# A change to a kernel

A Trainium2 kernel in Tile for eight cores. Each change is traced through the code before it is run; then its result is given, and at the end why.

## The inputs

From the reference program:

~~~python
kernel_name = 'mk_adj_resnorm_d2_adj_r2_051084'
~~~

The reference program's inputs, by name, type and shape, before any split over the cores:

~~~text
x: bfloat16 [128, 128, 512]
adj: bfloat16 [128, 128, 128]
L0_gnn_Wq: bfloat16 [512, 512]
L0_gnn_Wk: bfloat16 [512, 512]
L0_gnn_Wv: bfloat16 [512, 512]
L0_gnn_Wo: bfloat16 [512, 512]
L1_gnn_router_w: bfloat16 [512, 4]
L1_gnn_router_b: bfloat16 [4]
L1_gnn_expert_w: bfloat16 [4, 512, 512]
L1_gnn_bn_gamma: bfloat16 [4, 512]
L1_gnn_bn_beta: bfloat16 [4, 512]
~~~

## The kernel

This version passes the check below.

~~~python
from concourse import mybir
import concourse.bass as bass
from concourse.masks import make_identity
from concourse.libnrt import PhysicalAddress, logical_to_physical_core_id
from concourse.replica_groups import get_dma_mask_from_physical
F32 = mybir.dt.float32
BF = mybir.dt.bfloat16
I32 = mybir.dt.int32
ACT = mybir.ActivationFunctionType
OP = mybir.AluOpType
AX = mybir.AxisListType
NB = 16
G = 4
NH = 16
HD = 32
D = 512
N = 128
NCH = 8
W = NB // NCH
SCALE = D ** -0.5
GROUPS = [list(range(8))]
def input_shard_spec():
    c = ("core_a", "core_b", "hbm")
    return {"x": (c, None, None), "adj": (c, None, None)}
def kernel(tc, ins, outs):
    nc = tc.nc
    x_d, adj_d, out_d = ins["x"], ins["adj"], outs[0]
    with tc.sbuf_pool(name="per", bufs=1) as per:
        x1 = [per.tile([128, D], BF, name=f"x1_{b}") for b in range(NB)]
        ob = [per.tile([128, D], BF, name=f"ob_{b}") for b in range(NB)]
        ident = per.tile([128, 128], BF, name="ident")
        make_identity(nc, ident[:])
        idx_i = per.tile([128, NB], I32, name="idx_i")
        stat_sb = per.tile([8, 516], F32, name="stat_sb")
        gam = per.tile([128, 4, 4], BF, name="gam")
        bet = per.tile([128, 4, 4], BF, name="bet")
        phase1(tc, nc, ins, x1, ob, ident, idx_i, stat_sb, gam, bet)
        phase2(tc, nc, out_d, per, x1, ob, ident, idx_i, stat_sb, gam, bet)
def phase1(tc, nc, ins, x1, ob, ident, idx_i, stat_sb, gam, bet):
    x_d, adj_d = ins["x"], ins["adj"]
    with (
        tc.sbuf_pool(name="c1", bufs=1) as c1,
        tc.sbuf_pool(name="wk", bufs=2) as wk,
        tc.sbuf_pool(name="sm", bufs=4) as sm,
        tc.psum_pool(name="pw", bufs=7) as pw,
        tc.psum_pool(name="pst", bufs=1) as pst,
    ):
        xs = []
        adj = []
        wn = {}
        wT = {}
        for nm in ("Wq", "Wk", "Wv", "Wo"):
            wn[nm] = c1.tile([128, 4, D], BF, name=f"n{nm}")
            wT[nm] = c1.tile([128, 4, D], BF, name=f"t{nm}")
        ew = c1.tile([128, 4 * 4 * D], BF, name="ew")
        rw = c1.tile([128, 4, 4], BF, name="rw")
        rb = c1.tile([128, 4], BF, name="rb")
        rb4 = c1.tile([128, G, 4], F32, name="rb4")
        io4 = c1.tile([128, G, 4], F32, name="io4")
        mhalf = c1.tile([128, 1], F32, name="mhalf")
        o128 = c1.tile([128, 1], BF, name="o128")
        ohall = c1.tile([128, NB, 136], BF, name="ohall")
        ohf = c1.tile([128, NB, 4], F32, name="ohf")
        vt = [c1.tile([128, NH, HD + 1], BF, name=f"v{i}") for i in range(4)]
        adj_all = c1.tile([128, NB, N], BF, name="adj_all")
        def load_x(g):
            t = c1.tile([128, G, D], BF, name=f"x_{g}")
            sl = slice(g * G, g * G + G)
            if g == 0:
                for i in range(G):
                    nc.sync.dma_start(out=t[:, i, :], in_=x_d[i])
            else:
                nc.sync.dma_start(out=t[:], in_=x_d[sl].rearrange("b n d -> n b d"))
            nc.sync.dma_start(out=adj_all[:, sl, :], in_=adj_d[sl].rearrange("b n m -> n b m"))
            for i in range(G):
                xs.append(t[:, i, :])
                adj.append(adj_all[:, g * G + i, :])
        def load_w(nm, eng):
            eng.dma_start(out=wn[nm][:], in_=ins["L0_gnn_" + nm].rearrange("(c p) i -> p c i", p=128))
        load_w("Wq", nc.scalar)
        load_x(0)
        load_w("Wk", nc.scalar)
        load_w("Wv", nc.scalar)
        load_w("Wo", nc.scalar)
        load_x(1)
        with nc.allow_non_contiguous_dma("small parameter loads"):
            nc.sync.dma_start(out=rw[:], in_=ins["L1_gnn_router_w"].rearrange("(c p) e -> p c e", p=128))
            nc.sync.dma_start(out=rb[:], in_=ins["L1_gnn_router_b"][:].partition_broadcast(128))
        load_x(2)
        load_x(3)
        for e in range(4):
            nc.sync.dma_start(out=ew[:, e * 2048:(e + 1) * 2048].rearrange("p (c k) -> p c k", c=4),
                              in_=ins["L1_gnn_expert_w"][e].rearrange("(c p) k -> p c k", p=128))
        with nc.allow_non_contiguous_dma("small parameter loads"):
            for e in range(4):
                nc.sync.dma_start(out=gam[:, e, :], in_=ins["L1_gnn_bn_gamma"][e].rearrange("(c p) -> p c", p=128))
                nc.sync.dma_start(out=bet[:, e, :], in_=ins["L1_gnn_bn_beta"][e].rearrange("(c p) -> p c", p=128))
        nc.gpsimd.memset(mhalf[:], -0.5)
        nc.gpsimd.memset(o128[:], 1.0 / 128)
        nc.gpsimd.memset(ohall[:], 0.0)
        for v in vt:
            nc.gpsimd.memset(v[:, :, HD:HD + 1], 1.0)
        for g in range(G):
            for e in range(4):
                nc.gpsimd.memset(io4[:, g, e:e + 1], float(e - 4))
        nc.gpsimd.tensor_copy(rb4[:], rb[:].unsqueeze(1).to_broadcast([128, G, 4]))
        def transpose_w(nm):
            for ic in range(4):
                pt = pw.tile([128, D], BF, name="pt", tag="w")
                for oc in range(4):
                    nc.tensor.transpose(pt[:, oc * 128:(oc + 1) * 128], wn[nm][:, oc, ic * 128:(ic + 1) * 128], ident[:])
                nc.vector.tensor_copy(wT[nm][:, ic, :], pt[:])
        st = pst.tile([128, D], F32, name="st")
        aT = c1.tile([128, NB, N], BF, name="aT")
        rsall = c1.tile([128, NB, NH], F32, name="rsall")
        E = c1.tile([128, NB, N], BF, name="E")
        xaT, qT, kT, pt_, ot_, zT_ = {}, {}, {}, {}, {}, {}
        def xT(b):
            g, i = divmod(b, G)
            if i == 0:
                xaT[g] = wk.tile([128, 4, G * N], BF, name="xaT", bufs=3)
            pt = pw.tile([128, 5, N], BF, name="pt", tag="w")
            for c in range(4):
                nc.tensor.transpose(pt[:, c, :], xs[b][:, c * 128:(c + 1) * 128], ident[:])
            nc.tensor.transpose(pt[:, 4, :], adj[b], ident[:])
            nc.vector.tensor_copy(xaT[g][:, :, i * N:(i + 1) * N], pt[:, 0:4, :])
            nc.vector.tensor_copy(aT[:, b, :], pt[:, 4, :])
            nc.scalar.activation(E[:, b, :], aT[:, b, :], ACT.Exp, scale=2.0)
        def qk(g, c, which):
            dst, nm = ((qT, "Wq"), (kT, "Wk"))[which]
            if c == 0:
                dst[g] = wk.tile([128, 4, G * N], BF, name="qT" if which == 0 else "kT")
            pp = pw.tile([128, D], F32, name="pp", tag="w")
            for k in range(4):
                nc.tensor.matmul(pp[:], wT[nm][:, k, c * 128:(c + 1) * 128], xaT[g][:, k, :], start=(k == 0), stop=(k == 3))
            nc.scalar.copy(dst[g][:, c, :], pp[:])
        def vproj(b):
            g, i = divmod(b, G)
            v = vt[b % 4]
            pv = pw.tile([128, D], F32, name="pv", tag="w")
            for k in range(4):
                nc.tensor.matmul(pv[:], xaT[g][:, k, i * N:(i + 1) * N], wT["Wv"][:, k, :], start=(k == 0), stop=(k == 3))
            nc.scalar.copy(v[:, :, 0:HD], pv[:].rearrange("p (h d) -> p h d", h=NH))
        def scores(b):
            g, i = divmod(b, G)
            sl = slice(i * N, (i + 1) * N)
            s4 = [pw.tile([128, 4, N], F32, name=f"s{j}", tag="w") for j in range(4)]
            for c in range(4):
                for j in range(4):
                    pr = slice(32 * j, 32 * j + 32)
                    nc.tensor.matmul(s4[j][:, c, :], kT[g][pr, c, sl], qT[g][pr, c, sl], start=True, stop=True, skip_group_check=True)
            p = pt_[b] = wk.tile([128, NH, N], BF, name="p", bufs=3)
            for j in range(4):
                nc.scalar.activation(p[:, j * 4:j * 4 + 4, :], s4[j][:], ACT.Exp, scale=SCALE)
            for half in range(2):
                hs = slice(half * 8, half * 8 + 8)
                nc.vector.tensor_tensor(out=p[:, hs, :], in0=p[:, hs, :], in1=E[:, b, :].unsqueeze(1).to_broadcast([128, 8, N]), op=OP.mult)
        def pv(b):
            p, v = pt_[b], vt[b % 4]
            ot = ot_[b] = wk.tile([128, NH, HD], BF, name="ot")
            for hf in range(2):
                o = pw.tile([128, 8, HD + 1], F32, name="o", tag="w")
                for q in range(8):
                    h = hf * 8 + q
                    nc.tensor.matmul(o[:, q, :], p[:, (h % 4) * 4 + h // 4, :], v[:, h, :], start=True, stop=True, skip_group_check=True)
                rs = rsall[:, b, hf * 8:hf * 8 + 8].unsqueeze(2)
                nc.vector.reciprocal(rs, o[:, :, HD:HD + 1])
                nc.vector.tensor_tensor(out=ot[:, hf * 8:hf * 8 + 8, :], in0=o[:, :, 0:HD], in1=rs.to_broadcast([128, 8, HD]), op=OP.mult)
        def oTr(b):
            otf = ot_[b][:].rearrange("p h d -> p (h d)")
            po = pw.tile([128, 4, N], BF, name="po", tag="w")
            for c in range(4):
                nc.tensor.transpose(po[:, c, :], otf[:, c * 128:(c + 1) * 128], ident[:])
            oT = ot_[b] = wk.tile([128, 4, N], BF, name="oT")
            nc.vector.tensor_copy(oT[:], po[:])
        def wo_ln(b):
            oT = ot_[b]
            pa = pw.tile([128, D], F32, name="pa", tag="w")
            for c in range(4):
                nc.tensor.matmul(pa[:], oT[:, c, :], wT["Wo"][:, c, :], start=(c == 0), stop=(c == 3))
            h_ = wk.tile([128, D], F32, name="h_")
            nc.vector.tensor_tensor(out=h_[:], in0=pa[:], in1=xs[b], op=OP.add)
            bs = sm.tile([128, 6], F32, name="bs")
            nc.vector.bn_stats(bs[:], h_[:])
            mv = sm.tile([128, 2], F32, name="mv")
            nc.vector.bn_aggr(mv[:], bs[:])
            ve = sm.tile([128, 1], F32, name="ve")
            nc.gpsimd.tensor_scalar(out=ve[:], in0=mv[:, 1:2], scalar1=1e-5, scalar2=None, op0=OP.add)
            rstd = sm.tile([128, 1], F32, name="rstd")
            nc.gpsimd.tensor_tensor(out=rstd[:], in0=ve[:], in1=mhalf[:], op=OP.pow)
            nc.vector.tensor_scalar(out=x1[b][:], in0=h_[:], scalar1=mv[:, 0:1], scalar2=rstd[:], op0=OP.subtract, op1=OP.mult)
        def attn_safe(b):
            g, i = divmod(b, G)
            sl = slice(i * N, (i + 1) * N)
            v = vt[b % 4]
            ot = ot_[b] = wk.tile([128, NH, HD], BF, name="ot")
            a2 = wk.tile([128, N], F32, name="a2", bufs=1)
            nc.vector.tensor_scalar(out=a2[:], in0=adj[b], scalar1=2.0, scalar2=None, op0=OP.mult)
            for c in range(4):
                s4 = pw.tile([128, 4, N], F32, name="s4", tag="w")
                for j in range(4):
                    pr = slice(32 * j, 32 * j + 32)
                    nc.tensor.matmul(s4[:, j, :], qT[g][pr, c, sl], kT[g][pr, c, sl], start=True, stop=True, skip_group_check=True)
                lg = wk.tile([128, 4, N], F32, name="lg", bufs=1)
                nc.vector.scalar_tensor_tensor(out=lg[:], in0=s4[:], scalar=SCALE, in1=a2[:].unsqueeze(1).to_broadcast([128, 4, N]),
                                               op0=OP.mult, op1=OP.add)
                mx = sm.tile([128, 4, 1], F32, name="mx_s")
                mn = sm.tile([128, 4, 1], F32, name="mn_s")
                nc.vector.tensor_reduce(out=mx[:], in_=lg[:], axis=AX.X, op=OP.max)
                nc.vector.tensor_reduce(out=mn[:], in_=lg[:], axis=AX.X, op=OP.min)
                nc.vector.tensor_tensor(out=lg[:], in0=lg[:], in1=mx[:].to_broadcast([128, 4, N]), op=OP.subtract)
                nc.vector.tensor_tensor(out=mx[:], in0=mx[:], in1=mn[:], op=OP.subtract)
                nz = sm.tile([128, 4, 1], F32, name="nz_s")
                nc.vector.tensor_scalar(out=nz[:], in0=mn[:], scalar1=0.0, scalar2=None, op0=OP.not_equal)
                nc.vector.tensor_scalar(out=mx[:], in0=mx[:], scalar1=0.0, scalar2=None, op0=OP.not_equal)
                nc.vector.tensor_tensor(out=nz[:], in0=nz[:], in1=mx[:], op=OP.max)
                pe_ = wk.tile([128, 4, N], BF, name="pe_", bufs=1)
                nc.scalar.activation(pe_[:], lg[:], ACT.Exp)
                sr = sm.tile([128, 4, 1], F32, name="sr_s")
                nc.vector.tensor_reduce(out=sr[:], in_=pe_[:], axis=AX.X, op=OP.add)
                nc.vector.reciprocal(sr[:], sr[:])
                nc.vector.tensor_tensor(out=sr[:], in0=sr[:], in1=nz[:], op=OP.mult)
                pT = pw.tile([128, 4, N], BF, name="pT", tag="w")
                for j in range(4):
                    nc.tensor.transpose(pT[:, j, :], pe_[:, j, :], ident[:])
                ps = wk.tile([128, 4, N], BF, name="ps", bufs=1)
                nc.vector.tensor_copy(ps[:], pT[:])
                o = pw.tile([128, 4, HD + 1], F32, name="o_s", tag="w")
                for j in range(4):
                    nc.tensor.matmul(o[:, j, :], ps[:, j, :], v[:, c * 4 + j, :], start=True, stop=True, skip_group_check=True)
                nc.vector.tensor_tensor(out=ot[:, c * 4:c * 4 + 4, :], in0=o[:, :, 0:HD], in1=sr[:].to_broadcast([128, 4, HD]), op=OP.mult)
        def guard():
            bad = c1.tile([128, 2, NB * NH], F32, name="bad")
            rf = rsall[:].rearrange("p b h -> p (b h)")
            lo, hi = (1 - 1e-5) / 128, (1 + 1e-5) / 128
            nc.gpsimd.tensor_scalar(out=bad[:, 0, :], in0=rf, scalar1=2.0 ** -100, scalar2=2.0 ** 30, op0=OP.max, op1=OP.min)
            nc.gpsimd.tensor_scalar(out=bad[:, 1, :], in0=rf, scalar1=lo, scalar2=hi, op0=OP.max, op1=OP.min)
            nc.vector.tensor_tensor(out=bad[:, 0, :], in0=bad[:, 0, :], in1=rf, op=OP.not_equal)
            nc.vector.tensor_tensor(out=bad[:, 1, :], in0=bad[:, 1, :], in1=rf, op=OP.is_equal)
            b2 = sm.tile([128, 2], F32, name="b2")
            nc.vector.tensor_reduce(out=b2[:, 0:1], in_=bad[:], axis=AX.XY, op=OP.add)
            nc.vector.tensor_reduce(out=b2[:, 1:2], in_=amx[:], axis=AX.X, op=OP.max)
            nc.vector.tensor_scalar(out=b2[:, 1:2], in0=b2[:, 1:2], scalar1=13.5, scalar2=None, op0=OP.is_gt)
            nc.vector.tensor_tensor(out=b2[:, 0:1], in0=b2[:, 0:1], in1=b2[:, 1:2], op=OP.add)
            pf = pw.tile([1, 1], F32, name="pf", tag="w")
            nc.tensor.matmul(pf[:], b2[:, 0:1], o1f[:], start=True, stop=True)
            flag = c1.tile([1, 1], I32, name="flag")
            nc.vector.tensor_scalar(out=flag[:], in0=pf[:], scalar1=0.0, scalar2=None, op0=OP.not_equal)
            return flag
        amx = c1.tile([128, NB // G], F32, name="amx")
        o1f = c1.tile([128, 1], F32, name="o1f")
        nc.gpsimd.memset(o1f[:], 1.0)
        def guard_E(g):
            nc.vector.tensor_reduce(out=amx[:, g:g + 1], in_=aT[:, g * G:g * G + G, :].rearrange("p b n -> p (b n)"),
                                    axis=AX.X, op=OP.max, apply_absolute_value=True)
        R = 2
        def router(b0):
            pr = pw.tile([128, R, 8], F32, name="pr", tag="w")
            for i in range(R):
                for c in range(4):
                    nc.tensor.matmul(pr[:, i, c:c + 1], x1[b0 + i][:, c * 128:(c + 1) * 128], o128[:], start=True, stop=True, skip_group_check=True)
            xm = sm.tile([128, R, 4], F32, name="xm")
            nc.vector.tensor_copy(xm[:], pr[:, :, 0:4])
            xh = sm.tile([128, R, 4], BF, name="xh")
            nc.vector.tensor_copy(xh[:], xm[:])
            xl = sm.tile([128, R, 4], BF, name="xl")
            nc.vector.tensor_tensor(out=xl[:], in0=xm[:], in1=xh[:], op=OP.subtract)
            for i in range(R):
                for q, src in enumerate((xh, xl)):
                    for c in range(4):
                        nc.tensor.matmul(pr[:, i, 4:8], src[:, i, c:c + 1].to_broadcast([128, 128]), rw[:, c, :],
                                         start=(q == 0 and c == 0), stop=(q == 1 and c == 3), skip_group_check=True)
            sl = slice(b0, b0 + R)
            sc = sm.tile([128, R, 4], F32, name="sc")
            nc.vector.tensor_tensor(out=sc[:], in0=pr[:, :, 4:8], in1=rb4[:, 0:R, :], op=OP.add)
            mx = sm.tile([128, R, 1], F32, name="mx")
            nc.vector.tensor_reduce(out=mx[:], in_=sc[:], axis=AX.X, op=OP.max)
            eq = sm.tile([128, R, 4], F32, name="eq")
            nc.vector.tensor_tensor(out=eq[:], in0=sc[:], in1=mx[:].to_broadcast([128, R, 4]), op=OP.is_ge)
            nc.vector.tensor_tensor(out=eq[:], in0=eq[:], in1=io4[:, 0:R, :], op=OP.mult)
            am = sm.tile([128, R, 1], F32, name="am")
            nc.vector.tensor_reduce(out=am[:], in_=eq[:], axis=AX.X, op=OP.min)
            nc.vector.tensor_scalar(out=idx_i[:, sl], in0=am[:].rearrange("p g o -> p (g o)"), scalar1=4.0, scalar2=3.0, op0=OP.add, op1=OP.min)
            nc.vector.tensor_tensor(out=ohf[:, sl, :], in0=io4[:, 0:R, :], in1=am[:].to_broadcast([128, R, 4]), op=OP.is_equal)
            nc.vector.tensor_copy(ohall[:, sl, 4:8], ohf[:, sl, :])
        def zt(b):
            pz = pw.tile([128, 4, N], F32, name="pz", tag="w")
            for c in range(4):
                nc.tensor.matmul(pz[:, c, :], x1[b][:, c * 128:(c + 1) * 128], aT[:, b, :], start=True, stop=True, skip_group_check=True)
            zT_[b] = wk.tile([128, 4, N], BF, name="zT", bufs=6)
            nc.scalar.copy(zT_[b][:], pz[:])
        def moe(b):
            ev = nc.tensor.value_load(idx_i[0:1, b:b + 1], min_val=0, max_val=3)
            pu = pw.tile([128, D], F32, name="pu", tag="w")
            for c in range(4):
                nc.tensor.matmul(pu[:], zT_[b][:, c, :], ew[:, bass.ds(ev * 2048 + c * 512, 512)], start=(c == 0), stop=(c == 3))
            nc.scalar.copy(ob[b][:], pu[:])
            sq = sq_[b] = wk.tile([128, D], BF, name="sq", bufs=3)
            nc.scalar.activation(sq[:], ob[b][:], ACT.Square)
        sq_ = {}
        def stats(b):
            nc.tensor.matmul(st[:], ohall[:, b, 4:132], ob[b][:], start=(b == 0), stop=False, skip_group_check=True)
            nc.tensor.matmul(st[:], ohall[:, b, 0:128], sq_[b][:], start=False, stop=(b == NB - 1), skip_group_check=True)
        def finish():
            cnt = sm.tile([128, 4], F32, name="cnt")
            nc.vector.tensor_reduce(out=cnt[:], in_=ohf[:].rearrange("p b e -> p e b"), axis=AX.X, op=OP.add)
            nc.vector.tensor_copy(stat_sb[:, 512:516], cnt[0:8, :])
            nc.vector.tensor_copy(stat_sb[:, 0:512], st[0:8, :])
        for b in range(G):
            xT(b)
        transpose_w("Wq")
        for c in range(4):
            qk(0, c, 0)
        transpose_w("Wk")
        for c in range(4):
            qk(0, c, 1)
        transpose_w("Wv")
        vproj(0)
        transpose_w("Wo")
        for b in range(G, 2 * G):
            xT(b)
        def on(f, b, *a):
            if 0 <= b < NB:
                f(b, *a)
        LZ, LM = 3, 5
        for t in range(NB + LM + 2):
            g, i = divmod(t, G)
            on(scores, t)
            on(wo_ln, t - 2)
            if t < NB - G:
                qk(g + 1, i, 0)
            on(pv, t - 1)
            on(vproj, t + 1)
            on(xT, t + 2 * G)
            if t < NB - G:
                qk(g + 1, i, 1)
            if t >= LZ and (t - LZ) % R == R - 1 and t - LZ < NB:
                router(t - LZ - R + 1)
            on(zt, t - LZ)
            on(moe, t - LM)
            on(stats, t - LM - 1)
            on(oTr, t - 1)
            if i == G - 1 and g < NB // G:
                guard_E(g)
            if t == NB:
                flag = guard()
        finish()
        rv = nc.values_load(flag[0:1, 0:1], min_val=0, max_val=1)
        with tc.If(rv != 0):
            for g in range(NB // G):
                for i in range(G):
                    xT(g * G + i)
                for c in range(4):
                    qk(g, c, 0)
                    qk(g, c, 1)
                for b in range(g * G, g * G + G):
                    vproj(b)
                    attn_safe(b)
                    oTr(b)
                    wo_ln(b)
                    if b % R == R - 1:
                        router(b - R + 1)
                        for a in range(b - R + 1, b + 1):
                            zt(a)
                            moe(a)
                            stats(a)
            finish()
def phase2(tc, nc, out_d, per, x1, ob, ident, idx_i, stat_sb, gam, bet):
    with (
        tc.sbuf_pool(name="c2", bufs=1) as c2,
        tc.sbuf_pool(name="land", bufs=1) as lp,
        tc.sbuf_pool(name="w2", bufs=3) as w2,
        tc.psum_pool(name="p2", bufs=4) as p2,
    ):
        gat = c2.tile([64, 516], F32, name="gat")
        sel = c2.tile([64, 8, 8], F32, name="sel")
        sel1 = c2.tile([64, 8], F32, name="sel1")
        o64 = c2.tile([64, 128], F32, name="o64")
        ones = c2.tile([128, 128], BF, name="ones")
        nc.gpsimd.memset(o64[:], 16.0)
        nc.gpsimd.memset(ones[:], 1.0)
        nc.vector.tensor_reduce(out=sel1[:], in_=per_ident_view(nc, c2), axis=AX.X, op=OP.add)
        land = [lp.tile([128, 7, W, D], BF, name=f"land{j}") for j in range(NCH)]
        with tc.collective(replica_groups=GROUPS, shared_outs=[gat[:]], sems=1) as cc:
            inc = cc.remote_dma_broadcast_einops(gat[:], stat_sb[:], remote_sem=cc.sems[0], repeat="R p f -> S (R p) f")
            cc.wait_inc(cc.sems[0], inc, acquire=[gat[:]])
        pS = p2.tile([128, 4, 8], F32, name="pS", tag="a")
        for c in range(4):
            nc.tensor.matmul(pS[:, c, :], gat[:, c * 128:(c + 1) * 128], sel1[:], start=True, stop=True, skip_group_check=True)
        pC = p2.tile([128, 4], F32, name="pC", tag="b")
        nc.tensor.matmul(pC[:], o64[:], gat[:, 512:516], start=True, stop=True)
        rc = c2.tile([128, 4], F32, name="rc")
        nc.vector.tensor_scalar(out=rc[:], in0=pC[:], scalar1=1.0, scalar2=None, op0=OP.max)
        nc.vector.reciprocal(rc[:], rc[:])
        m_ = c2.tile([128, 4, 8], F32, name="m_")
        rc2 = c2.tile([128, 8], F32, name="rc2")
        nc.vector.tensor_copy(rc2[:, 0:4], rc[:])
        nc.vector.tensor_copy(rc2[:, 4:8], rc[:])
        nc.vector.tensor_tensor(out=m_[:], in0=pS[:], in1=rc2[:].unsqueeze(1).to_broadcast([128, 4, 8]), op=OP.mult)
        var = c2.tile([128, 4, 4], F32, name="var")
        nc.vector.tensor_tensor(out=var[:], in0=m_[:, :, 0:4], in1=m_[:, :, 0:4], op=OP.mult)
        nc.vector.tensor_tensor(out=var[:], in0=m_[:, :, 4:8], in1=var[:], op=OP.subtract)
        eps = c2.tile([128, 1], F32, name="eps")
        nc.gpsimd.memset(eps[:], 1e-5)
        sd = c2.tile([128, 4, 4], F32, name="sd")
        nc.scalar.activation(sd[:], var[:], ACT.Sqrt, bias=eps[:])
        nc.vector.reciprocal(sd[:], sd[:])
        A = c2.tile([128, 4, 4], F32, name="A")
        Bt = c2.tile([128, 4, 4], F32, name="Bt")
        nc.vector.tensor_tensor(out=A[:], in0=sd[:], in1=gam[:].rearrange("p e c -> p c e"), op=OP.mult)
        nc.vector.tensor_tensor(out=Bt[:], in0=m_[:, :, 0:4], in1=A[:], op=OP.mult)
        nc.vector.tensor_tensor(out=Bt[:], in0=bet[:].rearrange("p e c -> p c e"), in1=Bt[:], op=OP.subtract)
        tabA = c2.tile([128, 4 * D], BF, name="tabA")
        tabB = c2.tile([128, 4 * D], BF, name="tabB")
        for e in range(4):
            for src, tab in ((A, tabA), (Bt, tabB)):
                dg = w2.tile([128, 4, 128], BF, name="dg")
                nc.vector.tensor_tensor(out=dg[:], in0=ident[:].unsqueeze(1).to_broadcast([128, 4, 128]),
                                        in1=src[:, :, e:e + 1].to_broadcast([128, 4, 128]), op=OP.mult)
                pt = p2.tile([128, D], F32, name="pt", tag="a")
                nc.tensor.matmul(pt[:], ones[:], dg[:].rearrange("p c k -> p (c k)"), start=True, stop=True)
                nc.scalar.copy(tab[:, e * D:(e + 1) * D], pt[:])
        res = [w2.tile([128, W, D], BF, name=f"res{j}", bufs=1) for j in range(NCH)]
        for b in range(NB):
            ev = nc.vector.value_load(idx_i[0:1, b:b + 1], min_val=0, max_val=3)
            t = w2.tile([128, D], BF, name="t")
            nc.vector.tensor_tensor(out=t[:], in0=ob[b][:], in1=tabA[:, bass.ds(ev * D, D)], op=OP.mult)
            nc.vector.tensor_tensor(out=t[:], in0=t[:], in1=tabB[:, bass.ds(ev * D, D)], op=OP.add)
            r = w2.tile([128, D], BF, name="r")
            nc.vector.scalar_tensor_tensor(out=r[:], in0=t[:], scalar=0.0, in1=x1[b][:], op0=OP.max, op1=OP.add)
            bs = w2.tile([128, 6], F32, name="bs")
            nc.vector.bn_stats(bs[:], r[:])
            mv = w2.tile([128, 2], F32, name="mv")
            nc.vector.bn_aggr(mv[:], bs[:])
            s2 = w2.tile([128, 1], F32, name="s2")
            nc.scalar.activation(s2[:], mv[:, 1:2], ACT.Sqrt, bias=eps[:])
            nc.vector.reciprocal(s2[:], s2[:])
            nc.vector.tensor_scalar(out=res[b // W][:, b % W, :], in0=r[:], scalar1=mv[:, 0:1], scalar2=s2[:], op0=OP.subtract, op1=OP.mult)
        with tc.collective(replica_groups=GROUPS, shared_outs=[l[:] for l in land], sems=NCH) as cc:
            for arm in tc.SwitchCoreId([mybir.EngineType.Pool, mybir.EngineType.SP], n=256):
                rank = arm.logical % 8
                base = arm.logical - rank
                if rank == 0:
                    cc.wait_entry_barrier(synchronizes=[l[:] for l in land])
                    for j in range(NCH):
                        tot = 0
                        for r_ in range(1, 8):
                            sp = logical_to_physical_core_id(base + r_, arm.node_id_4)
                            tot += bin(get_dma_mask_from_physical(sp, arm.pa.phys)).count("1")
                        cc.wait_inc(cc.sems[j], tot, acquire=[land[j][:]])
                        nc.sync.dma_start(out=out_d[j * W:(j + 1) * W].rearrange("b n d -> n b d"), in_=res[j][:])
                        for r_ in range(1, 8):
                            o0 = NB * r_ + j * W
                            nc.sync.dma_start(out=out_d[o0:o0 + W].rearrange("b n d -> n b d"), in_=land[j][:, r_ - 1])
                else:
                    t_ = PhysicalAddress.from_phys(logical_to_physical_core_id(base, arm.node_id_4), arm.node_id_4)
                    mask = get_dma_mask_from_physical(arm.pa.phys, t_.phys)
                    for j in range(NCH):
                        cc.remote_dma(land[j][:, rank - 1], res[j][:], remote_sem=cc.sems[j], pid=t_.pnc,
                                      routing_id=t_.rid, dma_engine_mask=mask)
def per_ident_view(nc, pool):
    z = pool.tile([64, 8, 8], F32, name="selz")
    nc.gpsimd.memset(z[:], 0.0)
    nc.gpsimd.affine_select(out=z[:], in_=z[:], compare_op=OP.not_equal, fill=1.0, base=0,
                            pattern=[[-1, 8], [-8, 8]], channel_multiplier=1)
    return z[:]
~~~

## The check

Each version is built for the chip and then run in the instruction-level simulator with its race detector on. The run must end, and the outputs must be finite and agree with the reference within bounds. A version can fail by a data race, a semaphore race, a deadlock, NaN or inf, wrong values, a read of memory that it has not written, or a refusal by the build. The simulator fills memory that was never written with NaN and refuses most reads of bytes that still belong to an earlier tile. Tile gives a tile its slot at its first write; tiles of one tag take their slots in the order in which the code first writes them, while other ready work may be reordered; a deadlock over slots is found when the kernel is built.

## Change 1, to the kernel above

~~~diff
--- before.py
+++ after.py
@@ -245,7 +245,7 @@
             pf = pw.tile([1, 1], F32, name="pf", tag="w")
             nc.tensor.matmul(pf[:], b2[:, 0:1], o1f[:], start=True, stop=True)
             flag = c1.tile([1, 1], I32, name="flag")
-            nc.vector.tensor_scalar(out=flag[:], in0=pf[:], scalar1=0.0, scalar2=None, op0=OP.not_equal)
+            nc.vector.tensor_scalar(out=flag[:], in0=pf[:], scalar1=0.0, scalar2=None, op0=OP.is_equal)
             return flag
         amx = c1.tile([128, NB // G], F32, name="amx")
         o1f = c1.tile([128, 1], F32, name="o1f")
~~~

### Trace

1. The diff has one hunk, inside `guard()`. The last `tensor_scalar` that writes `flag` ([1,1] int32 in `c1`) from `pf` (PSUM, tag "w") changes `op0` from `OP.not_equal` to `OP.is_equal`. No shape, tag, semaphore or slot changes, and the instruction count is the same.

2. Operand legality. VectorE reads one PSUM input and writes SBUF, and `OP.is_equal` is already used on the same engine for `bad[:, 1, :]`. The result is 0 or 1, inside `min_val=0, max_val=1` of `values_load`. This closes the build question for the operand.

3. What is `pf` on ordinary data? `bad[:, 0, :]` is 1 only where `rf` leaves [2^-100, 2^30]. `bad[:, 1, :]` is 1 only where `rf` lies within 1e-5 relative of 1/128. `b2[:, 1:2]` is 1 only if |adj| exceeds 13.5. Ordinary drawn values are expected to give 0 throughout, so the matmul with `o1f` gives `pf` = 0. The old flag is then 0; the new flag is 1.

4. Are all inputs of the guard written? At t=16, `on(pv, t - 1)` runs pv(15) before `guard()`, so all 16 columns of `rsall` exist. `guard_E` runs at t=3, 7, 11, 15, filling `amx` columns 0 to 3. This closes.

5. With rv=1, `tc.If(rv != 0)` is entered, and the body that ordinary inputs skipped now executes. Does it compute the same function? At g=0, xT(0..3) refill `xaT`, `aT`, `E`; qk fills four chunks of `qT` and `kT`; vproj(0) writes `vt[0]`. At b=5, `vt[1]` is rewritten after attn_safe(1) read it, and Tile tracks that hazard. At b=15, router(14) rewrites `idx_i[:, 14:16]`, and moe and stats follow.

6. Does `st` add twice? stats(0) has `start=True` with a 128-column stationary operand, covering four quadrants, so the bits of the bank are cleared. Later matmuls add afresh, and the second `finish()` rewrites `stat_sb` before the broadcast in phase2. This closes.

7. Head order: `attn_safe` puts head c*4+j at `ps[:, j, :]` for each c and multiplies by `v[:, c * 4 + j, :]`. The fast path stores that head at `p[:, j*4+c]` and reads `(h % 4) * 4 + h // 4`, the same head. `nz` is 1 unless a row is all zero. Values agree up to bf16 rounding.

8. PSUM in the safe path. `scores` allocates four tiles, `s4[j]`, one per `pr = slice(32 * j, 32 * j + 32)`, so row groups 0, 32, 64, 96 write four banks. `attn_safe` allocates one `s4` per c, [128,4,128] fp32 = 2048 bytes, exactly one bank. It issues four K=32 matmuls from start partitions 0, 32, 64, 96 into columns 0-127, 128-255, 256-383, 384-511 of that bank, all 128 output partitions.

9. Does anything separate those four writes? They are on one engine, with no read between j=0 and j=3; the `lg` read comes after all four. The Trainium skill (PSUM) states that two TensorE writes from different row tiles of one tiling mode into one bank and quadrant raise a collision. The Trainium skill (TensorE) states that matmuls in distinct row groups run concurrently, starting about 4 ns apart. Tile gives two TensorE instructions queue order only, which does not suffice across row tiles.

10. The first occurrence is b=0, c=0; it repeats for each of 16 graphs and 4 chunks. Elsewhere, `ps` and `v` use all 128 partitions, so `o_s` and `pT` involve no row tiles. The transposes and `wo_ln` also have K=128. No other new access stands out.

11. Weighing: wrong values are unlikely, since the fallback computes the same attention. The unseparated row-tile writes into one bank in `attn_safe` are met on any run that enters the branch. The remaining doubt is whether the simulator's detector reports a collision between two writes of one engine. The forecast is a PSUM bank conflict, with a pass as the close alternative.

Verdict before the run: it fails with a data race (chance of passing: 45 in 100).

### Result

The version failed with a data race.

~~~text
concourse.bass_interp.WorkerRaceCondition: Worker process crashed during simulation: 1 (exit code 1), 2 (exit code 1), 3 (exit code 1), 4 (exit code 1), 5 (exit code 1), 6 (exit code 1), 7 (exit code 1), 8 (exit code 1)
Worker 1 raised bass_rust.PsumBankConflict: PSUM bank conflict (core 0): PE WRITE(s4_2840) and the earlier PE WRITE(s4_2840) both use PSUM bank 1, partitions 0-31, and nothing orders them: the earlier instruction is PE instruction #2771 and engine PE is only synchronized with PE instructions through #2721. PSUM collision: two Tensor Engine matmuls from different row tiles (stationary operands at SBUF partitions 0 and 32, tiling mode 32x128) write the same PSUM bank quadrant (partitions 0-127 and 0-127) without ordering. The PE array runs different row tiles of one tiling mode concurrently; on  [cut]
Prior Instruction I-2841 :  PE Matmult wait:S[Activation_88]>=183 out=[dt.float32@s4_2840_set:[[512, 128], [1, 128]]] in=[dt.bfloat16@kT_2788_set:[[2048, 32], [1, 128]], dt.bfloat16@qT_2781_set:[[2048, 32], [1, 128]]] start_tensor_calc=True stop_tensor_calc=True tile_size=(32, 128) tile_position=(0, 0) ldweights=False  layer=timed_kernel
Current Instruction I-2842 :  PE Matmult out=[dt.float32@s4_2840_set+128:[[512, 128], [1, 128]]] in=[dt.bfloat16@kT_2788_set+65536:[[2048, 32], [1, 128]], dt.bfloat16@qT_2781_set+65536:[[2048, 32], [1, 128]]] start_tensor_calc=True stop_tensor_calc=True tile_size=(32, 128) tile_position=(32, 0) ldweights=False  layer=timed_kernel
Prior Instruction Traceback:
File "kernel.py", line 37, in kernel
phase1(tc, nc, ins, x1, ob, ident, idx_i, stat_sb, gam, bet)
File "kernel.py", line 358, in phase1
attn_safe(b)
File "kernel.py", line 203, in attn_safe
nc.tensor.matmul(s4[:, j, :], qT[g][pr, c, sl], kT[g][pr, c, sl], start=True
~~~

## Trying a fix

Steps 8 and 9 found this fault. The message's I-2841 at tile_position (0, 0) and I-2842 at (32, 0) are the j=0 and j=1 matmuls of `attn_safe`, both writing `s4_2840` in bank 1, unordered. Giving each row tile its own PSUM tile would separate them.

~~~diff
--- before.py
+++ after.py
@@ -198,11 +198,12 @@
             nc.vector.tensor_scalar(out=a2[:], in0=adj[b], scalar1=2.0, scalar2=None, op0=OP.mult)
             for c in range(4):
-                s4 = pw.tile([128, 4, N], F32, name="s4", tag="w")
+                s4 = [pw.tile([128, N], F32, name=f"s4_{j}", tag="w") for j in range(4)]
                 for j in range(4):
                     pr = slice(32 * j, 32 * j + 32)
-                    nc.tensor.matmul(s4[:, j, :], qT[g][pr, c, sl], kT[g][pr, c, sl], start=True, stop=True, skip_group_check=True)
+                    nc.tensor.matmul(s4[j][:], qT[g][pr, c, sl], kT[g][pr, c, sl], start=True, stop=True, skip_group_check=True)
                 lg = wk.tile([128, 4, N], F32, name="lg", bufs=1)
-                nc.vector.scalar_tensor_tensor(out=lg[:], in0=s4[:], scalar=SCALE, in1=a2[:].unsqueeze(1).to_broadcast([128, 4, N]),
-                                               op0=OP.mult, op1=OP.add)
+                for j in range(4):
+                    nc.vector.scalar_tensor_tensor(out=lg[:, j, :], in0=s4[j][:], scalar=SCALE, in1=a2[:],
+                                                   op0=OP.mult, op1=OP.add)
                 mx = sm.tile([128, 4, 1], F32, name="mx_s")
                 mn = sm.tile([128, 4, 1], F32, name="mn_s")
~~~

Four live tiles of tag "w" put the row groups in four banks, as `scores` does. Each bank is reused only after VectorE has read it. Four score tiles plus `pT` and `o_s` make six of seven slots, so no slot deadlock is expected, and `lg` gets the same values. The remaining risk is the rest of the branch, which had not run past this point: a second race, or a router choice that bf16 rounding tips over. Both seem less likely than a pass. Chance of passing: 83 in 100.

The patched version passed the check.

The pass confirms that with four score tiles the detector finds no conflict, and that the fallback, still entered through the unchanged `OP.is_equal`, gives outputs within bounds; the patched version was not run on a chip. The patch cures the fault. It gives up three more of the seven slots of tag "w" per `c`, and one `scalar_tensor_tensor` over four heads becomes four. It leaves the inverted test in place: where the guard finds bad values, `pf` is not 0, `flag` becomes 0 and the fallback is skipped. This run, which entered the fallback, does not test that case.

## Why change 1 failed

The deciding rule is in the message and in the Trainium skill's PSUM page: TensorE writes from different row tiles of one tiling mode into one bank and quadrant need ordering, even at disjoint columns, and queue order does not give it. The same lines stand in the kernel before the change, where the untaken branch protected them. A chip would be harmed too: that page measured a collision error at four or more fp32 columns per matmul, and each of these writes 128.

The trace in hindsight. The forecast was right, and for the true cause. Step 9 decided it, on the four writes set out in step 8; step 3 supplied the entry into the branch. The message settles step 11's doubt: the detector does report two unordered writes of one engine. Step 3's "expected to give 0" rested on input values that are not printed; reaching `attn_safe` confirms that the flag was 1. Step 7's agreement of values was not reached by the failing run; the pass of the patched version bears it out within the check's bounds.

To carry over. When a change makes a formerly skipped branch run, check that branch's matmuls for operands starting at different 32-partition row groups that write one PSUM bank and quadrant without ordering.
